# A change to a kernel

A Trainium2 kernel in Tile for eight cores. Each change is traced through the code before it is run; then its result is given, and at the end why.

## The inputs

From the reference program:

~~~python
kernel_name = 'mk_xattn_ffn_d1_seqx_r4_90013c'
~~~

The reference program's inputs, by name, type and shape, before any split over the cores:

~~~text
x: bfloat16 [4, 512, 512]
fside_BxS2xS2_0: bfloat16 [4, 512, 512]
ctx_1024: bfloat16 [4, 512, 256]
L0_ffn_gate_w: bfloat16 [8, 512]
L0_ffn_w1: bfloat16 [8, 512, 2048]
L0_ffn_b1: bfloat16 [8, 2048]
L0_ffn_w2: bfloat16 [8, 2048, 512]
L0_ffn_b2: bfloat16 [8, 512]
~~~

## The kernel

This version passes the check below.

~~~python
import concourse.bass as bass
import concourse.tile as tile
from concourse import mybir
from concourse.libnrt import CoreAddress, get_dma_mask_from_physical
from concourse.libnrt_rust import logical_to_physical_core_id
BF = mybir.dt.bfloat16
F16 = mybir.dt.float16
F32 = mybir.dt.float32
U32 = mybir.dt.uint32
U16 = mybir.dt.uint16
ALU = mybir.AluOpType
ACTF = mybir.ActivationFunctionType
AX = mybir.AxisListType
RND = 1536.0
EPS = 1e-6
LN_EPS = 1e-5
QMAX = 127.0
GROUPS = [list(range(8))]
PRE = 768
def input_shard_spec():
    return {
        "x": (("core_a", "core_b"), "hbm", None),
        "fside_BxS2xS2_0": (("core_a", "core_b"), None, None),
        "ctx_1024": (("core_a", "core_b"), None, None),
    }
def kernel(tc, ins, outs):
    nc = tc.nc
    x, guw, dw_in = ins["x"], ins["fside_BxS2xS2_0"], ins["ctx_1024"]
    gate_w, w1, b1, w2, b2 = (ins["L0_ffn_" + n] for n in ("gate_w", "w1", "b1", "w2", "b2"))
    out = outs[0]
    out_rows = out[:, :, :].rearrange("b s d -> (b s) d")
    V, S, G, PE = nc.vector, nc.scalar, nc.gpsimd, nc.tensor
    with tc.sbuf_pool(name="sb", bufs=1) as sb, tc.psum_pool(name="ps", bufs=7) as pp, \
            tc.psum_pool(name="pq", bufs=1) as pq:
        def T(shape, dt, name):
            return sb.tile(shape, dt, name=name)
        def P(shape, dt, name):
            return pp.tile(shape, dt, name=name, tag="ps")
        ident = T([128, 128], BF, "ident")
        identh = T([128, 128], F16, "identh")
        ones = T([128, 128], BF, "ones")
        xt = T([128, 2, 512], BF, "xt")
        w2s = [T([128, 16, 512], BF, f"w2s{k}") for k in range(2)]
        w = w2s[1][:, 0:4, :]
        wab = w2s[1][:, 4:8, :]
        wT = w2s[1][:, 8:12, :]
        dw = T([128, 4, 256], BF, "dw")
        gw = T([8, 512], BF, "gw")
        b1r = T([128, 128], BF, "b1r")
        w1p = T([128, 8, 4, PRE], BF, "w1p")
        gat = [T([128, 8, 512], BF, f"gat{t}") for t in range(2)]
        axp = T([128, 4], F32, "axp")
        amp = T([128, 2], F32, "amp")
        lgall = T([1, 8, 8], F32, "lgall")
        epsb = T([128, 1], F32, "epsb")
        dum = T([128, 1], F32, "dum")
        wrm = T([128, 512], BF, "wrm")
        wps = [pq.tile([128, 512], F32, name="wps", tag="pq")]
        def warm(n, cols=256):
            for _ in range(n):
                PE.matmul(wps[0][:, 0:cols], ones[:], wrm[:, 0:cols], start=True, stop=True)
        def dummy(func):
            S.activation(dum[:], epsb[:], func)
        with tc.manual_schedule():
            xr = x[0].rearrange("(t p) d -> p t d", p=128)
            wr = guw[0].rearrange("(k p j) d -> k p j d", k=2, p=128)
            nc.sync.dma_start(out=xt[:, 0, :], in_=xr[:, 0, :])
            nc.sync.dma_start(out=xt[:, 1, :], in_=xr[:, 1, :])
            for k in range(2):
                nc.sync.dma_start(out=w[:, 2 * k:2 * k + 2, :], in_=wr[k])
            nc.sync.dma_start(out=dw[:], in_=dw_in[0].rearrange("(t p) d -> p t d", p=128))
            nc.sync.dma_start(out=gw[:], in_=gate_w[:, :])
            nc.sync.dma_start(out=b1r[:], in_=b1[:, :].rearrange("e (t p) -> (e t) p", p=128))
            G.memset(ident[:], 0.0)
            G.affine_select(out=ident[:], in_=ident[:], compare_op=ALU.not_equal, fill=1.0, base=0,
                            pattern=[[-1, 128]], channel_multiplier=1)
            V.memset(epsb[:], LN_EPS)
            V.memset(ones[:], 1.0)
            V.memset(wrm[:], 1.0)
            dummy(ACTF.Sqrt)
        with tc.collective(replica_groups=GROUPS, sems=7,
                           shared_outs=[axp[:], amp[:], lgall[:], gat[0][:], gat[1][:]]) as cc, tc.manual_schedule():
            G.memset(gat[0][:], 0.0)
            G.memset(gat[1][:, 0:4, :], 0.0)
            V.tensor_copy(identh[:], ident[:])
            xn = T([128, 2, 512], BF, "xn")
            st = T([128, 2, 6], F32, "st")
            mv = T([128, 2, 2], F32, "mv")
            sd = T([128, 2], F32, "sd")
            rs = T([128, 2], F32, "rs")
            xnT = T([128, 2, 4, 128], BF, "xnT")
            amx = T([128, 2, 4], BF, "amx")
            axo = T([128, 4], F32, "axo")
            ptx = []
            def xtrans(t):
                ps = P([128, 4, 128], BF, f"ptx{t}")
                for c in range(4):
                    PE.transpose(ps[:, c, :], xn[:, t, c * 128:(c + 1) * 128], ident[:])
                ptx.append(ps)
            ptw = {}
            def wtrans(c):
                ps = P([128, 4, 128], BF, f"wt{c}")
                for t in range(4):
                    PE.transpose(ps[:, t, :], w[:, t, c * 128:(c + 1) * 128], ident[:])
                ptw[c] = ps
            def norm(dst, src, mvt, rst, t):
                V.tensor_scalar(dst[:, t, :], src[:, t, :], mvt[:, t, 0:1], rst[:, t:t + 1], ALU.subtract, ALU.mult)
            V.bn_stats(st[:, 0, :], xt[:, 0, :])
            V.bn_aggr(mv[:, 0, :], st[:, 0, :])
            S.activation(sd[:, 0:1], mv[:, 0, 1:2], ACTF.Sqrt, bias=epsb[:])
            V.bn_stats(st[:, 1, :], xt[:, 1, :])
            V.reciprocal(rs[:, 0:1], sd[:, 0:1])
            V.bn_aggr(mv[:, 1, :], st[:, 1, :])
            S.activation(wab[:, 0, :], w[:, 0, :], ACTF.Abs)
            S.activation(sd[:, 1:2], mv[:, 1, 1:2], ACTF.Sqrt, bias=epsb[:])
            norm(xn, xt, mv, rs, 0)
            V.reciprocal(rs[:, 1:2], sd[:, 1:2])
            norm(xn, xt, mv, rs, 1)
            aw = T([128, 4], F32, "aw")
            adw = T([128, 2], F32, "adw")
            adh = T([128, 2, 2], F32, "adh")
            dwT = T([128, 2, 512], BF, "dwT")
            ptd = []
            def dtr(c):
                if c == 0:
                    ps = P([128, 4, 128], BF, "dwt0")
                else:
                    ps = pq.tile([128, 4, 128], BF, name="dwt1", tag="pq")
                for t in range(4):
                    PE.transpose(ps[:, t, :], dw[:, t, :].rearrange("p (i j) -> p j i", j=2)[:, c, :], ident[:])
                ptd.append(ps)
            def xcopy(t):
                S.copy(xnT[:, t, :, :], ptx[t][:])
            def wcopy(c):
                S.copy(wT[:, c, :], ptw[c][:].rearrange("p t o -> p (t o)"))
            def maxrow(dst, src):
                V.tensor_reduce(dst, src, AX.X, ALU.max, apply_absolute_value=True)
            def absT(src, n, name):
                ps = P([128, n, 128], BF, name)
                for c in range(n):
                    PE.transpose(ps[:, c, :], src(c), ident[:])
                return ps
            for t in range(1, 4):
                S.activation(wab[:, t, :], w[:, t, :], ACTF.Abs)
            def swap(mine, theirs, sem):
                incs = set()
                for arm in tc.SwitchCoreId([mybir.EngineType.Pool], n=128):
                    r = arm.logical % 8
                    p = logical_to_physical_core_id(arm.logical - r + (r ^ 1), arm.node_id_4)
                    dst = CoreAddress.from_physical(p)
                    mask = get_dma_mask_from_physical(arm.pa.phys, p)
                    incs.add(mask.bit_count())
                    incs.add(get_dma_mask_from_physical(p, arm.pa.phys).bit_count())
                    cc.remote_dma(theirs[:], mine[:], remote_sem=sem, pid=dst.pnc, routing_id=dst.rid, dma_engine_mask=mask)
                assert len(incs) == 1
                return incs.pop()
            warm(8, 512)
            xtrans(0)
            wtrans(0)
            xtrans(1)
            wtrans(1)
            dtr(0)
            wcopy(0)
            for t in range(2):
                maxrow(amx[:, t, :], ptx[t][:])
            V.tensor_tensor(wab[:, 0:2, :], wab[:, 0:2, :], wab[:, 2:4, :], ALU.max)
            axr = T([128, 4], F32, "axr")
            V.scalar_tensor_tensor(axo[:], amx[:, 0, :], EPS, amx[:, 1, :], ALU.max, ALU.max)
            V.tensor_tensor(wab[:, 0, :], wab[:, 0, :], wab[:, 1, :], ALU.max)
            V.reciprocal(axr[:], axo[:])
            incx = swap(axr, axp, cc.sems[6])
            def preload(lo, hi, e0, e1):
                V.memset(w1p[:, e0:e1, 0, lo:lo + 1], 0.0)
                for e in range(e0, e1):
                    nc.sync.dma_start(out=w1p[:, e, :, lo:hi], in_=w1[e, :, lo:hi].rearrange("(c p) f -> p c f", p=128))
            preload(0, 256, 0, 8)
            preload(256, PRE, 0, 3)
            xcopy(0)
            wcopy(1)
            xcopy(1)
            S.copy(dwT[:, 0, :], ptd[0][:].rearrange("p t o -> p (t o)"))
            pwa = absT(lambda c: wab[:, 0, c * 128:(c + 1) * 128], 4, "pwa")
            for c in range(2, 4):
                wtrans(c)
            wcopy(2)
            V.tensor_reduce(aw[:], pwa[:], AX.X, ALU.max)
            def diag_s(dst, sc_, c):
                V.tensor_scalar(dst[:, c, :], ident[:], sc_[:, c:c + 1], None, ALU.mult)
            def diag_si(dst, sc_, c):
                V.tensor_scalar(dst[:, c, :], ident[:], sc_[:, c:c + 1], 1.0 / EPS, ALU.mult, ALU.min)
            q1 = T([128, 4], F32, "q1")
            r1 = T([128, 4], F32, "r1")
            s1 = T([128, 4], F32, "s1")
            s1i = T([128, 4], F32, "s1i")
            ds1 = T([128, 4, 128], BF, "ds1")
            ds1i = T([128, 4, 128], BF, "ds1i")
            cc.wait_inc(cc.sems[6], incx, acquire=[axp[:]])
            V.tensor_tensor(q1[:], axp[:], axr[:], ALU.min)
            V.scalar_tensor_tensor(r1[:], aw[:], EPS, q1[:], ALU.max, ALU.mult)
            S.activation(s1i[:], r1[:], ACTF.Sqrt)
            wcopy(3)
            dummy(ACTF.Silu)
            maxrow(adh[:, 0, 0:1], dwT[:, 0, 0:256])
            V.reciprocal(s1[:], s1i[:])
            for c in range(4):
                diag_si(ds1i, s1i, c)
            V.tensor_scalar(s1[:], s1[:], EPS, None, ALU.max)
            G.tensor_scalar(ds1[:, 3, :], ident[:], s1[:, 3:4], None, ALU.mult)
            for c in range(3):
                diag_s(ds1, s1, c)
            warm(4)
            wxn = {}
            def scaled(name, lhs, dsx, nch):
                ps = P([128, nch * 128], F32, name)
                for c in range(nch):
                    PE.matmul(ps[:, c * 128:(c + 1) * 128], lhs(c), dsx[:, c, :], start=True, stop=True)
                wxn[name] = ps
            rm = T([128, 6], F32, "rm")
            sc = T([128, 6], BF, "sc")
            scf = T([128, 6], F32, "scf")
            mm = T([128, 6], F32, "mm")
            qn = T([128, 6, 512], F16, "qn")
            xq = T([128, 4, 256], BF, "xq")
            wq = T([128, 4, 512], BF, "wq")
            order = [("x", 0, 0), ("x", 1, 1), ("w", 0, 2), ("w", 2, 3), ("w", 1, 4), ("w", 3, 5)]
            def lhs_of(kind, t):
                if kind == "x":
                    return lambda c: xnT[:, t, c, :]
                return lambda c: wT[:, c, t * 128:(t + 1) * 128]
            for kind, t, i in order:
                scaled(f"ws{i}", lhs_of(kind, t), ds1 if kind == "w" else ds1i, 4)
            def red(i):
                V.tensor_reduce(rm[:, i:i + 1], wxn[f"ws{i}"][:], AX.X, ALU.max, apply_absolute_value=True)
            def mkscale(i, n=2):
                V.tensor_scalar(sc[:, i:i + n], rm[:, i:i + n], EPS, 1.0 / QMAX, ALU.max, ALU.mult)
            def mkm(i, n=2):
                V.reciprocal(mm[:, i:i + n], sc[:, i:i + n])
                G.tensor_copy(scf[:, i:i + n], sc[:, i:i + n])
            def quant(i):
                S.activation(qn[:, i, :], wxn[f"ws{i}"][:], ACTF.Copy, bias=RND, scale=mm[:, i:i + 1])
            tp = {}
            def qtrans(i):
                ps = P([128, 4, 128], F16, f"qt{i}")
                for c in range(4):
                    PE.transpose(ps[:, c, :], qn[:, i, c * 128:(c + 1) * 128], identh[:])
                tp[i] = ps
            def qevac(i, dst, t):
                V.tensor_scalar(dst[:, :, t * 128:(t + 1) * 128], tp[i][:], RND, None, ALU.subtract)
            xd = T([128, 2, 512], BF, "xd")
            tx = {}
            def xdeq(t):
                V.tensor_scalar(xd[:, t, :], qn[:, t, :], RND, scf[:, t:t + 1], ALU.subtract, ALU.mult)
            def xqtrans(t):
                ps = P([128, 4, 128], BF, f"xqt{t}")
                for c in range(4):
                    PE.transpose(ps[:, c, :], xd[:, t, c * 128:(c + 1) * 128], ident[:])
                tx[t] = ps
            def xevac(t):
                V.tensor_copy(xq[:, :, t * 128:(t + 1) * 128], tx[t][:])
            junk = T([128, 2, 512], BF, "junk")
            wsa = T([128, 3, 512], BF, "wsa")
            def abs_(i):
                S.activation(wsa[:, i - 2, :], wxn[f"ws{i}"][:], ACTF.Abs)
            def max_(i):
                V.tensor_scalar(junk[:, i % 2, :], wsa[:, i - 2, :], 0.0, None, ALU.max, ALU.max, accum_out=rm[:, i:i + 1])
            for i in range(2, 5):
                abs_(i)
            red(0); red(1); mkscale(0)
            max_(2)
            mkm(0)
            quant(0); quant(1)
            warm(14)
            max_(3)
            mkscale(2)
            max_(4)
            mkm(2)
            quant(2); quant(3)
            mkscale(4, 1)
            xdeq(0)
            xqtrans(0)
            mkm(4, 1)
            quant(4)
            red(5)
            xdeq(1)
            qtrans(2)
            xqtrans(1)
            mkscale(5, 1)
            xevac(0)
            mkm(5, 1)
            quant(5)
            G.memset(gat[1][:, 4:8, :], 0.0)
            qevac(2, wq, 0)
            xevac(1)
            qtrans(3)
            qevac(3, wq, 2)
            hps = {}
            def half(j, k):
                hp = P([128, 256], F32, f"hp{j}{k}")
                o = j + 2 * k
                hps[j, k] = hp
                for t in range(2 if o == 0 else 1):
                    ts = slice(t * 128, (t + 1) * 128) if o == 0 else slice(0, 256)
                    for c in range(4):
                        PE.matmul(hp[:, ts], wq[:, c, o * 128:(o + 1) * 128], xq[:, c, ts], start=(c == 0), stop=(c == 3))
                    if o == 0 and t == 0:
                        qtrans(4)
            dtr(1)
            S.activation(wsa[:, 0, :], ptd[1][:].rearrange("p t o -> p (t o)"), ACTF.Abs)
            half(0, 0)
            qtrans(5)
            half(0, 1)
            adwe = T([128, 2], F32, "adwe")
            radw = T([128, 2], F32, "radw")
            qevac(4, wq, 1)
            maxrow(adh[:, 1, 0:1], dwT[:, 0, 256:512])
            qevac(5, wq, 3)
            half(1, 0)
            half(1, 1)
            aT = T([128, 2, 256], BF, "aT")
            sil = T([128, 2, 256], BF, "sil")
            amo = T([128, 2], F32, "amo")
            amoe = T([128, 2], F32, "amoe")
            for j in range(2):
                S.activation(sil[:, j, :], hps[j, 0][:], ACTF.Silu, scale=scf[:, 2 + 2 * j:3 + 2 * j])
                if j == 0:
                    S.copy(dwT[:, 1, :], ptd[1][:].rearrange("p t o -> p (t o)"))
                V.scalar_tensor_tensor(aT[:, j, :], hps[j, 1][:], scf[:, 3 + 2 * j:4 + 2 * j], sil[:, j, :],
                                       ALU.mult, ALU.mult)
                if j == 0:
                    V.scalar_tensor_tensor(adwe[:, 0:1], adh[:, 0, 0:1], EPS, adh[:, 1, 0:1], ALU.max, ALU.max)
                maxrow(amo[:, j:j + 1], aT[:, j, :])
                if j == 0:
                    V.tensor_scalar(junk[:, 0, :], wsa[:, 0, :], EPS, None, ALU.max, ALU.max, accum_out=adwe[:, 1:2])
            wps[0] = pq.tile([128, 512], F32, name="wps2", tag="pq")
            warm(7)
            dummy(ACTF.Sqrt)
            inc = swap(amo, amp, cc.sems[0])
            gp = P([128, 4, 8], BF, "gp")
            for c in range(4):
                PE.transpose(gp[:, c, :], gw[:, c * 128:(c + 1) * 128], ident[0:8, 0:8])
            gT = T([128, 4, 8], BF, "gT")
            gTf = T([128, 4, 8], F32, "gTf")
            b1p = P([128, 128], BF, "b1p")
            PE.transpose(b1p[:], b1r[:], ident[:])
            b1T = T([128, 8, 16], F32, "b1T")
            warm(4)
            V.reciprocal(radw[:], adwe[:])
            V.tensor_scalar(adwe[:], adwe[:], EPS * EPS, EPS, ALU.mult, ALU.max)
            V.tensor_tensor(amoe[:], adwe[:], amo[:], ALU.max)
            cc.wait_inc(cc.sems[0], inc, acquire=[amp[:]])
            q2 = T([128, 2], F32, "q2")
            s2 = T([128, 2], F32, "s2")
            s2i = T([128, 2], F32, "s2i")
            ds2 = T([128, 2, 128], BF, "ds2")
            ds2i = T([128, 2, 128], BF, "ds2i")
            for c in range(2):
                V.scalar_tensor_tensor(q2[:, c:c + 1], amp[:, c:c + 1], amoe[:, c:c + 1], radw[:, c:c + 1], ALU.max, ALU.mult)
            S.activation(s2[:], q2[:], ACTF.Sqrt)
            preload(256, PRE, 3, 8)
            S.activation(ds2[:, 1, :], ident[:], ACTF.Copy, scale=s2[:, 1:2])
            diag_s(ds2, s2, 0)
            V.reciprocal(s2i[:], s2[:])
            for c in range(2):
                diag_s(ds2i, s2i, c)
            S.copy(dum[0:1, :], gat[0][0:1, 0, 0:1])
            S.copy(dum[0:1, :], gat[1][0:1, 0, 0:1])
            S.copy(gT[:], gp[:])
            S.copy(gTf[:], gp[:])
            S.copy(b1T[:].rearrange("p e t -> p (e t)"), b1p[:])
            warm(3)
            rm2 = T([128, 6], F32, "rm2")
            sc2 = T([128, 6], BF, "sc2")
            scf2 = T([128, 6], F32, "scf2")
            mm2 = T([128, 6], F32, "mm2")
            qn2 = qn[:, :, 0:256]
            aq = T([128, 2, 256], BF, "aq")
            dq = T([128, 2, 512], BF, "dq")
            p2 = {}
            def scaled2(i0, lhs, dsx):
                ps = P([128, 2, 256], F32, f"w2s_{i0}")
                for k in range(2):
                    for c in range(2):
                        PE.matmul(ps[:, k, c * 128:(c + 1) * 128], lhs(k, c), dsx[:, c, :], start=True, stop=True)
                p2[i0] = ps
            def red2(i0):
                V.tensor_reduce(rm2[:, i0:i0 + 2], p2[i0][:], AX.X, ALU.max, apply_absolute_value=True)
            def mkscale2(i0, n):
                V.tensor_scalar(sc2[:, i0:i0 + n], rm2[:, i0:i0 + n], EPS, 1.0 / QMAX, ALU.max, ALU.mult)
            def mkm2(i0, n):
                V.reciprocal(mm2[:, i0:i0 + n], sc2[:, i0:i0 + n])
                G.tensor_copy(scf2[:, i0:i0 + n], sc2[:, i0:i0 + n])
            def quant2(i0):
                for k in range(2):
                    S.activation(qn2[:, i0 + k, :], p2[i0][:, k, :], ACTF.Copy, bias=RND, scale=mm2[:, i0 + k:i0 + k + 1])
            adqn = T([128, 2, 256], BF, "adqn")
            def adeq(k):
                V.tensor_scalar(adqn[:, k, :], qn2[:, k, :], RND, scf2[:, k:k + 1], ALU.subtract, ALU.mult)
            def atrans(k):
                ps = P([128, 2, 128], BF, f"a2t_{k}")
                for c in range(2):
                    PE.transpose(ps[:, c, :], adqn[:, k, c * 128:(c + 1) * 128], ident[:])
                V.tensor_copy(aq[:, :, k * 128:(k + 1) * 128], ps[:])
            scaled2(2, lambda k, c: dwT[:, c, k * 128:(k + 1) * 128], ds2)
            scaled2(4, lambda k, c: dwT[:, c, (k + 2) * 128:(k + 3) * 128], ds2)
            scaled2(0, lambda k, c: aT[:, c, k * 128:(k + 1) * 128], ds2i)
            yp0 = P([128, 512], F32, "yp0")
            yp1 = [P([128, 256], F32, f"yp1{h}") for h in range(2)]
            PE.matmul(yp0[:], ident[:], xt[:, 0, :], start=True, stop=False)
            for h in range(2):
                PE.matmul(yp1[h][:], ident[:], xt[:, 1, h * 256:(h + 1) * 256], start=True, stop=False)
            dqn = T([128, 4, 256], BF, "dqn")
            def ddeq(k):
                V.tensor_scalar(dqn[:, k, :], qn2[:, 2 + k, :], RND, scf2[:, 2 + k:3 + k], ALU.subtract, ALU.mult)
            def dtrans(k0):
                ps = P([128, 2, 2, 128], BF, f"dqt_{k0}")
                for k in range(2):
                    for c in range(2):
                        PE.transpose(ps[:, c, k, :], dqn[:, k0 + k, c * 128:(c + 1) * 128], ident[:])
                dtp[k0] = ps
            dtp = {}
            def devac(eng, k0):
                op = eng.copy if eng is S else eng.tensor_copy
                op(dq[:, :, k0 * 128:k0 * 128 + 256], dtp[k0][:].rearrange("p c k o -> p c (k o)"))
            ws2a = wsa
            def abs2(i0, b):
                S.activation(ws2a[:, b, :], p2[i0][:].rearrange("p k n -> p (k n)"), ACTF.Abs)
            def max2(i0, b, k):
                V.tensor_scalar(junk[:, k, 0:256], ws2a[:, b, k * 256:k * 256 + 256], 0.0, None, ALU.max, ALU.max,
                                accum_out=rm2[:, i0 + k:i0 + k + 1])
            red2(2)
            abs2(4, 0)
            abs2(0, 1)
            mkscale2(2, 2)
            mkm2(2, 2)
            quant2(2)
            max2(4, 0, 0)
            max2(4, 0, 1)
            mkscale2(4, 2)
            max2(0, 1, 0)
            mkm2(4, 2)
            quant2(4)
            max2(0, 1, 1)
            ddeq(0)
            mkscale2(0, 2)
            ddeq(1)
            mkm2(0, 2)
            quant2(0)
            ddeq(2)
            ddeq(3)
            warm(14)
            dtrans(0)
            dtrans(2)
            adeq(0)
            devac(V, 0)
            devac(S, 2)
            adeq(1)
            atrans(0)
            atrans(1)
            x1 = T([128, 2, 512], F32, "x1")
            st2 = T([128, 3, 6], F32, "st2")
            mv2 = T([128, 2, 2], F32, "mv2")
            sd2 = T([128, 2], F32, "sd2")
            rs2 = T([128, 2], F32, "rs2")
            xn2 = T([128, 2, 512], BF, "xn2")
            for j in range(2):
                PE.matmul(yp0[:], aq[:, j, 0:128], dq[:, j, :], start=False, stop=(j == 1))
            for h in range(2):
                for j in range(2):
                    PE.matmul(yp1[h][:], aq[:, j, 128:256], dq[:, j, h * 256:(h + 1) * 256], start=False, stop=(j == 1))
            x1b = T([128, 512], BF, "x1b")
            wrm2 = T([128, 8], BF, "wrm2")
            nmb = T([128, 1], BF, "nmb")
            rsb = T([128, 1], BF, "rsb")
            V.bn_stats(st2[:, 0, :], yp0[:])
            for h in range(2):
                S.copy(x1[:, 1, h * 256:(h + 1) * 256], yp1[h][:])
            S.copy(x1[:, 0, :], yp0[:])
            V.bn_stats(st2[:, 1, :], x1[:, 1, 0:256])
            G.tensor_copy(x1b[:], x1[:, 1, :])
            V.bn_aggr(mv2[:, 0, :], st2[:, 0, :])
            S.activation(sd2[:, 0:1], mv2[:, 0, 1:2], ACTF.Sqrt, bias=epsb[:])
            V.bn_stats(st2[:, 2, :], x1[:, 1, 256:512])
            V.bn_aggr(mv2[:, 1, :], st2[:, 1:3, :])
            V.reciprocal(rs2[:, 0:1], sd2[:, 0:1])
            V.memset(wrm2[:], 1.0)
            S.activation(sd2[:, 1:2], mv2[:, 1, 1:2], ACTF.Sqrt, bias=epsb[:])
            G.tensor_scalar(nmb[:], mv2[:, 1, 0:1], -1.0, None, ALU.mult)
            def norm2(t):
                norm(xn2, x1, mv2, rs2, t)
            norm2(0)
            with nc.allow_low_precision(reason="column sums for the router, rounded like xn2"):
                V.reciprocal(rsb[:], sd2[:, 1:2])
            V.reciprocal(rs2[:, 1:2], sd2[:, 1:2])
            dummy(ACTF.Gelu_apprx_tanh)
            PE.matmul(wps[0][:, 0:8], ones[:], wrm2[:], start=True, stop=True)
            warm(2)
            warm(1, 128)
            xsp = P([128, 4], F32, "xsp")
            for c in range(4):
                cs = slice(c * 128, (c + 1) * 128)
                PE.matmul(xsp[:, c:c + 1], xn2[:, 0, cs], ones[:, 0:1], start=True, stop=False)
                PE.matmul(xsp[:, c:c + 1], nmb[:].to_broadcast([128, 128]), rsb[:], start=False, stop=False)
                PE.matmul(xsp[:, c:c + 1], x1b[:, cs], rsb[:], start=False, stop=True)
            xs = T([128, 4], F32, "xs")
            V.tensor_copy(xs[:], xsp[:])
            norm2(1)
            xn2T = T([128, 4, 256], BF, "xn2T")
            x2t = [P([128, 2, 256], BF, f"x2t{i}") for i in range(2)]
            def x2trans(t, c):
                PE.transpose(x2t[c // 2][:, c % 2, t * 128:(t + 1) * 128], xn2[:, t, c * 128:(c + 1) * 128], ident[:])
            for c in range(3):
                x2trans(0, c)
            lp = P([1, 8], F32, "lp")
            for c in range(4):
                PE.matmul(lp[:], xs[:, c:c + 1], gTf[:, c, :], start=(c == 0), stop=(c == 3))
            lr = T([1, 8], F32, "lr")
            V.tensor_copy(lr[:], lp[:])
            inc = cc.remote_dma_broadcast_einops(lgall[:], lr[:], remote_sem=cc.sems[1], repeat="R p f -> S p R f")
            def touch(lo, cols):
                for e in range(8):
                    PE.matmul(wps[0][:, 0:cols], w1p[:, e, 0, lo:lo + 128], wrm[:, 0:cols], start=True, stop=True)
            x2trans(0, 3)
            warm(1, 192)
            x2trans(1, 0)
            x2trans(1, 1)
            V.tensor_copy(xn2T[:, 0:2, :], x2t[0][:])
            x2trans(1, 2)
            x2trans(1, 3)
            S.copy(xn2T[:, 2:4, :], x2t[1][:])
            touch(0, 128)
            touch(256, 64)
            Lp = P([128, 2, 8], F32, "Lp")
            for t in range(2):
                for c in range(4):
                    PE.matmul(Lp[:, t, :], xn2T[:, c, t * 128:(t + 1) * 128], gT[:, c, :], start=(c == 0), stop=(c == 3))
            cc.wait_inc(cc.sems[1], inc, acquire=[lgall[:]])
            lsum = T([1, 8], F32, "lsum")
            V.tensor_reduce(lsum[:], lgall[:].rearrange("p r e -> p e r"), AX.X, ALU.add)
            top = T([1, 8], F32, "top")
            V.max(top[:], lsum[:])
            idx = T([1, 8], U32, "idx")
            V.max_index(idx[:], top[:], lsum[:])
            first = [PRE, 0]
            w1s = [T([128, 4, 2048 - first[k]], BF, f"w1s{k}") for k in range(2)]
            b2s = T([128, 2, 512], BF, "b2s")
            b1s = T([128, 2, 16], F32, "b1s")
            ls = T([128, 2, 2], F32, "ls")
            es = []
            ep = []
            ev = []
            def load(eng, k):
                return eng.value_load(idx[0:1, k:k + 1], min_val=0, max_val=7)
            for k in range(2):
                es.append(load(nc.sync, k))
                src = w1[bass.ds(es[k], 1), :, :].rearrange("e (c p) f -> p (e c) f", p=128)
                cuts = [PRE, 1024, 1280, 1664, 2048] if k == 0 else [0, 512, 1024, 1536, 2048]
                for lo, hi in zip(cuts, cuts[1:]):
                    nc.sync.dma_start(out=w1s[k][:, :, lo - first[k]:hi - first[k]], in_=src[:, :, lo:hi])
                ev.append(load(nc.vector, k))
                V.tensor_copy(b1s[:, k, :], b1T[:, bass.ds(ev[k], 1), :].rearrange("p e t -> p (e t)"))
            for k in range(2):
                nc.sync.dma_start(out=b2s[:, k, :], in_=b2[bass.ds(es[k], 1), :].to_broadcast([128, 512]))
                src = w2[bass.ds(es[k], 1), :, :].rearrange("e (t p) d -> p (e t) d", p=128)
                for q in range(4):
                    nc.sync.dma_start(out=w2s[k][:, q * 4:(q + 1) * 4, :], in_=src[:, q * 4:(q + 1) * 4, :])
            hT = [T([128, 16, 256], BF, f"hT{k}") for k in range(2)]
            def hid(k, f):
                ps = P([128, 256], F32, f"fh{k}_{f}")
                for c in range(4):
                    if f * 128 < first[k]:
                        lhs = w1p[:, bass.ds(ep[k], 1), c, f * 128:(f + 1) * 128].rearrange("p e f -> p (e f)")
                    else:
                        lhs = w1s[k][:, c, f * 128 - first[k]:f * 128 - first[k] + 128]
                    PE.matmul(ps[:], lhs, xn2T[:, c, :], start=(c == 0), stop=(c == 3))
                S.activation(hT[k][:, f, :], ps[:], ACTF.Gelu_apprx_tanh, bias=b1s[:, k, f:f + 1])
            ep.append(load(nc.tensor, 0))
            for f in range(7):
                hid(0, f)
            L = T([128, 2, 8], F32, "L")
            V.tensor_copy(L[:], Lp[:])
            for k in range(2):
                V.tensor_copy(ls[:, :, k:k + 1], L[:, :, bass.ds(ev[k], 1)])
            for f in range(7, 16):
                hid(0, f)
            for f in range(16):
                hid(1, f)
            mx = T([128, 2], F32, "mx")
            V.tensor_tensor(mx[:], ls[:, :, 0], ls[:, :, 1], ALU.max)
            df = T([128, 2, 2], F32, "df")
            for k in range(2):
                V.tensor_tensor(df[:, :, k], ls[:, :, k], mx[:], ALU.subtract)
            ex = T([128, 2, 2], F32, "ex")
            S.activation(ex[:], df[:], ACTF.Exp)
            sm = T([128, 2], F32, "sm")
            V.tensor_tensor(sm[:], ex[:, :, 0], ex[:, :, 1], ALU.add)
            V.reciprocal(sm[:], sm[:])
            rw = T([128, 2, 2], F32, "rw")
            for k in range(2):
                V.tensor_tensor(rw[:, :, k], ex[:, :, k], sm[:], ALU.mult)
            for t in range(2):
                for k in range(2):
                    V.scalar_tensor_tensor(x1[:, t, :], b2s[:, k, :], rw[:, t, k:k + 1], x1[:, t, :], ALU.mult, ALU.add)
            fin = [T([128, 512], BF, f"fin{t}") for t in range(2)]
            acc = [T([128, 512], F32, f"acc{t}") for t in range(2)]
            ov = out_rows.rearrange("(r t p) d -> t p r d", t=2, p=128)
            def store(t, lo, hi):
                nc.sync.dma_start(out=ov[t][:, 0:1, lo:hi], in_=fin[t][:, lo:hi].rearrange("p (o d) -> p o d", o=1))
                nc.sync.dma_start(out=ov[t][:, 1:8, lo:hi], in_=gat[t][:, 1:8, lo:hi])
            def send(i, t, lo, hi, stored):
                for arm in tc.SwitchCoreId([mybir.EngineType.Pool, mybir.EngineType.SP], n=128):
                    r = arm.logical % 8
                    base = arm.logical - r
                    p0 = logical_to_physical_core_id(base, arm.node_id_4)
                    if r == 0:
                        total = 0
                        for q in range(1, 8):
                            pq_ = logical_to_physical_core_id(base + q, arm.node_id_4)
                            total += get_dma_mask_from_physical(pq_, p0).bit_count()
                        cc.wait_inc(cc.sems[2 + i], total, acquire=[gat[t][:, :, lo:hi]])
                        if stored:
                            store(t, *stored)
                    else:
                        dst = CoreAddress.from_physical(p0)
                        cc.remote_dma(gat[t][:, r, lo:hi], fin[t][:, lo:hi], remote_sem=cc.sems[2 + i], pid=dst.pnc,
                                      routing_id=dst.rid, dma_engine_mask=get_dma_mask_from_physical(arm.pa.phys, p0))
            def down(k, t, lo, hi):
                ps = P([128, hi - lo], F32, f"fy{k}{t}{lo}")
                for f in range(16):
                    PE.matmul(ps[:], hT[k][:, f, t * 128:(t + 1) * 128], w2s[k][:, f, lo:hi], start=(f == 0), stop=(f == 15))
                base, dst = (x1[:, t, lo:hi], acc[t]) if k == 0 else (acc[t][:, lo:hi], fin[t])
                V.scalar_tensor_tensor(dst[:, lo:hi], ps[:], rw[:, t, k:k + 1], base, ALU.mult, ALU.add)
            down(0, 0, 0, 512)
            down(0, 1, 0, 256)
            down(1, 0, 0, 512)
            send(0, 0, 0, 512, (0, 512))
            down(1, 1, 0, 256)
            send(1, 1, 0, 256, (0, 256))
            down(0, 1, 256, 384)
            down(1, 1, 256, 384)
            send(2, 1, 256, 384, None)
            down(0, 1, 384, 512)
            down(1, 1, 384, 512)
            send(3, 1, 384, 512, (256, 512))
~~~

## The check

Each version is built for the chip and then run in the instruction-level simulator with its race detector on. The run must end, and the outputs must be finite and agree with the reference within bounds. A version can fail by a data race, a semaphore race, a deadlock, NaN or inf, wrong values, a read of memory that it has not written, or a refusal by the build. The simulator fills memory that was never written with NaN and refuses most reads of bytes that still belong to an earlier tile. Tile gives a tile its slot at its first write; tiles of one tag take their slots in the order in which the code first writes them, while other ready work may be reordered; a deadlock over slots is found when the kernel is built.

## Change 1, to the kernel above

~~~diff
--- before.py
+++ after.py
@@ -44,12 +44,14 @@
         w = w2s[1][:, 0:4, :]
         wab = w2s[1][:, 4:8, :]
         wT = w2s[1][:, 8:12, :]
-        dw = T([128, 4, 256], BF, "dw")
+        dw = T([128, 2, 4, 128], BF, "dw")
         gw = T([8, 512], BF, "gw")
         b1r = T([128, 128], BF, "b1r")
         w1p = T([128, 8, 4, PRE], BF, "w1p")
         gat = [T([128, 8, 512], BF, f"gat{t}") for t in range(2)]
-        axp = T([128, 4], F32, "axp")
+        axp = T([128, 8], F32, "axp")
+        wm = [T([128, 514], BF, f"wm{k}") for k in range(2)]
+        wv = [T([128, 514], BF, f"wv{k}") for k in range(2)]
         amp = T([128, 2], F32, "amp")
         lgall = T([1, 8, 8], F32, "lgall")
         epsb = T([128, 1], F32, "epsb")
@@ -63,12 +65,14 @@
             S.activation(dum[:], epsb[:], func)
         with tc.manual_schedule():
             xr = x[0].rearrange("(t p) d -> p t d", p=128)
-            wr = guw[0].rearrange("(k p j) d -> k p j d", k=2, p=128)
             nc.sync.dma_start(out=xt[:, 0, :], in_=xr[:, 0, :])
             nc.sync.dma_start(out=xt[:, 1, :], in_=xr[:, 1, :])
-            for k in range(2):
-                nc.sync.dma_start(out=w[:, 2 * k:2 * k + 2, :], in_=wr[k])
-            nc.sync.dma_start(out=dw[:], in_=dw_in[0].rearrange("(t p) d -> p t d", p=128))
+            h = nc.sync.partition_id() % 2
+            wr = guw[0].rearrange("(k h p) d -> h p k d", k=2, h=2)
+            nc.sync.dma_start(out=w[:, 0:2, :], in_=wr[bass.ds(h, 1)].rearrange("h p k d -> p (h k) d"))
+            dr = dw_in[0].rearrange("(t p) (h i) -> h p t i", p=128, h=2)
+            for c, hc in enumerate((h, 1 - h)):
+                nc.sync.dma_start(out=dw[:, c, :, :], in_=dr[bass.ds(hc, 1)].rearrange("h p t i -> p (h t) i"))
             nc.sync.dma_start(out=gw[:], in_=gate_w[:, :])
             nc.sync.dma_start(out=b1r[:], in_=b1[:, :].rearrange("e (t p) -> (e t) p", p=128))
             G.memset(ident[:], 0.0)
@@ -78,8 +82,8 @@
             V.memset(ones[:], 1.0)
             V.memset(wrm[:], 1.0)
             dummy(ACTF.Sqrt)
-        with tc.collective(replica_groups=GROUPS, sems=7,
-                           shared_outs=[axp[:], amp[:], lgall[:], gat[0][:], gat[1][:]]) as cc, tc.manual_schedule():
+        with tc.collective(replica_groups=GROUPS, sems=9,
+                           shared_outs=[axp[:], amp[:], wv[0][:], wv[1][:], lgall[:], gat[0][:], gat[1][:]]) as cc, tc.manual_schedule():
             G.memset(gat[0][:], 0.0)
             G.memset(gat[1][:, 0:4, :], 0.0)
             V.tensor_copy(identh[:], ident[:])
@@ -98,11 +102,12 @@
                     PE.transpose(ps[:, c, :], xn[:, t, c * 128:(c + 1) * 128], ident[:])
                 ptx.append(ps)
             ptw = {}
-            def wtrans(c):
-                ps = P([128, 4, 128], BF, f"wt{c}")
-                for t in range(4):
-                    PE.transpose(ps[:, t, :], w[:, t, c * 128:(c + 1) * 128], ident[:])
-                ptw[c] = ps
+            def wtrans(q):
+                ps = P([128, 2, 2, 128], BF, f"wt{q}")
+                for c in range(2):
+                    for t in range(2):
+                        PE.transpose(ps[:, c, t, :], w[:, t, (2 * q + c) * 128:(2 * q + c + 1) * 128], ident[:])
+                ptw[q] = ps
             def norm(dst, src, mvt, rst, t):
                 V.tensor_scalar(dst[:, t, :], src[:, t, :], mvt[:, t, 0:1], rst[:, t:t + 1], ALU.subtract, ALU.mult)
             V.bn_stats(st[:, 0, :], xt[:, 0, :])
@@ -127,12 +132,12 @@
                 else:
                     ps = pq.tile([128, 4, 128], BF, name="dwt1", tag="pq")
                 for t in range(4):
-                    PE.transpose(ps[:, t, :], dw[:, t, :].rearrange("p (i j) -> p j i", j=2)[:, c, :], ident[:])
+                    PE.transpose(ps[:, t, :], dw[:, c, t, :], ident[:])
                 ptd.append(ps)
             def xcopy(t):
                 S.copy(xnT[:, t, :, :], ptx[t][:])
-            def wcopy(c):
-                S.copy(wT[:, c, :], ptw[c][:].rearrange("p t o -> p (t o)"))
+            def wcopy(q):
+                S.copy(wT[:, 2 * q:2 * q + 2, 0:256], ptw[q][:].rearrange("p c t o -> p c (t o)"))
             def maxrow(dst, src):
                 V.tensor_reduce(dst, src, AX.X, ALU.max, apply_absolute_value=True)
             def absT(src, n, name):
@@ -140,7 +145,7 @@
                 for c in range(n):
                     PE.transpose(ps[:, c, :], src(c), ident[:])
                 return ps
-            for t in range(1, 4):
+            for t in range(1, 2):
                 S.activation(wab[:, t, :], w[:, t, :], ACTF.Abs)
             def swap(mine, theirs, sem):
                 incs = set()
@@ -159,16 +164,18 @@
             wtrans(0)
             xtrans(1)
             wtrans(1)
+            ex = T([128, 8], F32, "ex1")
+            V.tensor_tensor(wab[:, 0, :], wab[:, 0, :], wab[:, 1, :], ALU.max)
+            pwa = absT(lambda c: wab[:, 0, c * 128:(c + 1) * 128], 4, "pwa")
             dtr(0)
             wcopy(0)
             for t in range(2):
                 maxrow(amx[:, t, :], ptx[t][:])
-            V.tensor_tensor(wab[:, 0:2, :], wab[:, 0:2, :], wab[:, 2:4, :], ALU.max)
-            axr = T([128, 4], F32, "axr")
-            V.scalar_tensor_tensor(axo[:], amx[:, 0, :], EPS, amx[:, 1, :], ALU.max, ALU.max)
-            V.tensor_tensor(wab[:, 0, :], wab[:, 0, :], wab[:, 1, :], ALU.max)
-            V.reciprocal(axr[:], axo[:])
-            incx = swap(axr, axp, cc.sems[6])
+            V.tensor_reduce(aw[:], pwa[:], AX.X, ALU.max)
+            V.scalar_tensor_tensor(ex[:, 0:4], amx[:, 0, :], EPS, amx[:, 1, :], ALU.max, ALU.max)
+            V.tensor_scalar(aw[:], aw[:], EPS, None, ALU.max)
+            V.reciprocal(ex[:, 4:8], aw[:])
+            incx = swap(ex, axp, cc.sems[6])
             def preload(lo, hi, e0, e1):
                 V.memset(w1p[:, e0:e1, 0, lo:lo + 1], 0.0)
                 for e in range(e0, e1):
@@ -179,35 +186,28 @@
             wcopy(1)
             xcopy(1)
             S.copy(dwT[:, 0, :], ptd[0][:].rearrange("p t o -> p (t o)"))
-            pwa = absT(lambda c: wab[:, 0, c * 128:(c + 1) * 128], 4, "pwa")
-            for c in range(2, 4):
-                wtrans(c)
-            wcopy(2)
-            V.tensor_reduce(aw[:], pwa[:], AX.X, ALU.max)
             def diag_s(dst, sc_, c):
                 V.tensor_scalar(dst[:, c, :], ident[:], sc_[:, c:c + 1], None, ALU.mult)
-            def diag_si(dst, sc_, c):
-                V.tensor_scalar(dst[:, c, :], ident[:], sc_[:, c:c + 1], 1.0 / EPS, ALU.mult, ALU.min)
-            q1 = T([128, 4], F32, "q1")
+            q1 = T([128, 8], F32, "q1")
             r1 = T([128, 4], F32, "r1")
             s1 = T([128, 4], F32, "s1")
             s1i = T([128, 4], F32, "s1i")
             ds1 = T([128, 4, 128], BF, "ds1")
             ds1i = T([128, 4, 128], BF, "ds1i")
             cc.wait_inc(cc.sems[6], incx, acquire=[axp[:]])
-            V.tensor_tensor(q1[:], axp[:], axr[:], ALU.min)
-            V.scalar_tensor_tensor(r1[:], aw[:], EPS, q1[:], ALU.max, ALU.mult)
-            S.activation(s1i[:], r1[:], ACTF.Sqrt)
-            wcopy(3)
+            V.tensor_tensor(q1[:, 0:4], axp[:, 0:4], ex[:, 0:4], ALU.max)
+            V.tensor_tensor(q1[:, 4:8], axp[:, 4:8], ex[:, 4:8], ALU.min)
+            V.tensor_tensor(r1[:], q1[:, 0:4], q1[:, 4:8], ALU.mult)
+            S.activation(s1[:], r1[:], ACTF.Sqrt)
             dummy(ACTF.Silu)
             maxrow(adh[:, 0, 0:1], dwT[:, 0, 0:256])
-            V.reciprocal(s1[:], s1i[:])
-            for c in range(4):
-                diag_si(ds1i, s1i, c)
             V.tensor_scalar(s1[:], s1[:], EPS, None, ALU.max)
             G.tensor_scalar(ds1[:, 3, :], ident[:], s1[:, 3:4], None, ALU.mult)
             for c in range(3):
                 diag_s(ds1, s1, c)
+            V.reciprocal(s1i[:], s1[:])
+            for c in range(4):
+                diag_s(ds1i, s1i, c)
             warm(4)
             wxn = {}
             def scaled(name, lhs, dsx, nch):
@@ -215,14 +215,14 @@
                 for c in range(nch):
                     PE.matmul(ps[:, c * 128:(c + 1) * 128], lhs(c), dsx[:, c, :], start=True, stop=True)
                 wxn[name] = ps
-            rm = T([128, 6], F32, "rm")
-            sc = T([128, 6], BF, "sc")
-            scf = T([128, 6], F32, "scf")
-            mm = T([128, 6], F32, "mm")
+            rm = T([128, 4], F32, "rm")
+            sc = T([128, 4], BF, "sc")
+            scf = T([128, 4], F32, "scf")
+            scv = T([128, 2], F32, "scv")
+            mm = T([128, 4], F32, "mm")
             qn = T([128, 6, 512], F16, "qn")
             xq = T([128, 4, 256], BF, "xq")
-            wq = T([128, 4, 512], BF, "wq")
-            order = [("x", 0, 0), ("x", 1, 1), ("w", 0, 2), ("w", 2, 3), ("w", 1, 4), ("w", 3, 5)]
+            order = [("w", 0, 0), ("w", 1, 1), ("x", 0, 2), ("x", 1, 3)]
             def lhs_of(kind, t):
                 if kind == "x":
                     return lambda c: xnT[:, t, c, :]
@@ -244,12 +244,14 @@
                 for c in range(4):
                     PE.transpose(ps[:, c, :], qn[:, i, c * 128:(c + 1) * 128], identh[:])
                 tp[i] = ps
-            def qevac(i, dst, t):
-                V.tensor_scalar(dst[:, :, t * 128:(t + 1) * 128], tp[i][:], RND, None, ALU.subtract)
+            def msg(m):
+                return m[:, 0:512].rearrange("p (c o) -> p c o", c=4)
+            def qevac(k):
+                V.tensor_scalar(msg(wm[k]), tp[k][:], RND, None, ALU.subtract)
             xd = T([128, 2, 512], BF, "xd")
             tx = {}
             def xdeq(t):
-                V.tensor_scalar(xd[:, t, :], qn[:, t, :], RND, scf[:, t:t + 1], ALU.subtract, ALU.mult)
+                V.tensor_scalar(xd[:, t, :], qn[:, 2 + t, :], RND, scf[:, 2 + t:3 + t], ALU.subtract, ALU.mult)
             def xqtrans(t):
                 ps = P([128, 4, 128], BF, f"xqt{t}")
                 for c in range(4):
@@ -259,61 +261,59 @@
                 V.tensor_copy(xq[:, :, t * 128:(t + 1) * 128], tx[t][:])
             junk = T([128, 2, 512], BF, "junk")
             wsa = T([128, 3, 512], BF, "wsa")
-            def abs_(i):
-                S.activation(wsa[:, i - 2, :], wxn[f"ws{i}"][:], ACTF.Abs)
-            def max_(i):
-                V.tensor_scalar(junk[:, i % 2, :], wsa[:, i - 2, :], 0.0, None, ALU.max, ALU.max, accum_out=rm[:, i:i + 1])
-            for i in range(2, 5):
-                abs_(i)
-            red(0); red(1); mkscale(0)
-            max_(2)
-            mkm(0)
-            quant(0); quant(1)
-            warm(14)
-            max_(3)
-            mkscale(2)
-            max_(4)
-            mkm(2)
-            quant(2); quant(3)
-            mkscale(4, 1)
-            xdeq(0)
-            xqtrans(0)
-            mkm(4, 1)
-            quant(4)
-            red(5)
-            xdeq(1)
-            qtrans(2)
-            xqtrans(1)
-            mkscale(5, 1)
-            xevac(0)
-            mkm(5, 1)
-            quant(5)
-            G.memset(gat[1][:, 4:8, :], 0.0)
-            qevac(2, wq, 0)
-            xevac(1)
-            qtrans(3)
-            qevac(3, wq, 2)
+            def abs_(i, b):
+                S.activation(wsa[:, b, :], wxn[f"ws{i}"][:], ACTF.Abs)
+            def max_(i, b):
+                V.tensor_scalar(junk[:, i % 2, :], wsa[:, b, :], 0.0, None, ALU.max, ALU.max, accum_out=rm[:, i:i + 1])
             hps = {}
             def half(j, k):
                 hp = P([128, 256], F32, f"hp{j}{k}")
-                o = j + 2 * k
                 hps[j, k] = hp
-                for t in range(2 if o == 0 else 1):
-                    ts = slice(t * 128, (t + 1) * 128) if o == 0 else slice(0, 256)
-                    for c in range(4):
-                        PE.matmul(hp[:, ts], wq[:, c, o * 128:(o + 1) * 128], xq[:, c, ts], start=(c == 0), stop=(c == 3))
-                    if o == 0 and t == 0:
-                        qtrans(4)
+                src = msg((wm, wv)[j][k])
+                for c in range(4):
+                    PE.matmul(hp[:], src[:, c, :], xq[:, c, :], start=(c == 0), stop=(c == 3))
+            red(0)
+            abs_(1, 1)
+            mkscale(0, 1)
+            abs_(3, 2)
+            mkm(0, 1)
+            G.tensor_copy(wm[0][:, 512:514], sc[:, 0:1].to_broadcast([128, 2]))
+            quant(0)
+            max_(1, 1)
+            mkscale(1, 1)
+            red(2)
+            mkm(1, 1)
+            G.tensor_copy(wm[1][:, 512:514], sc[:, 1:2].to_broadcast([128, 2]))
+            quant(1)
+            max_(3, 2)
+            mkscale(2, 2)
+            warm(10)
+            qtrans(0)
+            qevac(0)
+            incw = [swap(wm[0], wv[0], cc.sems[7])]
+            mkm(2, 2)
+            quant(2)
+            quant(3)
+            qtrans(1)
+            qevac(1)
+            incw.append(swap(wm[1], wv[1], cc.sems[8]))
+            G.memset(gat[1][:, 4:8, :], 0.0)
+            maxrow(adh[:, 1, 0:1], dwT[:, 0, 256:512])
+            xdeq(0)
+            xqtrans(0)
+            xevac(0)
+            xdeq(1)
+            xqtrans(1)
             dtr(1)
             S.activation(wsa[:, 0, :], ptd[1][:].rearrange("p t o -> p (t o)"), ACTF.Abs)
-            half(0, 0)
-            qtrans(5)
-            half(0, 1)
+            xevac(1)
             adwe = T([128, 2], F32, "adwe")
             radw = T([128, 2], F32, "radw")
-            qevac(4, wq, 1)
-            maxrow(adh[:, 1, 0:1], dwT[:, 0, 256:512])
-            qevac(5, wq, 3)
+            half(0, 0)
+            half(0, 1)
+            for k in range(2):
+                cc.wait_inc(cc.sems[7 + k], incw[k], acquire=[wv[k][:]])
+                G.tensor_copy(scv[:, k:k + 1], wv[k][:, 512:513])
             half(1, 0)
             half(1, 1)
             aT = T([128, 2, 256], BF, "aT")
@@ -321,10 +321,10 @@
             amo = T([128, 2], F32, "amo")
             amoe = T([128, 2], F32, "amoe")
             for j in range(2):
-                S.activation(sil[:, j, :], hps[j, 0][:], ACTF.Silu, scale=scf[:, 2 + 2 * j:3 + 2 * j])
+                S.activation(sil[:, j, :], hps[j, 0][:], ACTF.Silu, scale=(scf, scv)[j][:, 0:1])
                 if j == 0:
                     S.copy(dwT[:, 1, :], ptd[1][:].rearrange("p t o -> p (t o)"))
-                V.scalar_tensor_tensor(aT[:, j, :], hps[j, 1][:], scf[:, 3 + 2 * j:4 + 2 * j], sil[:, j, :],
+                V.scalar_tensor_tensor(aT[:, j, :], hps[j, 1][:], (scf, scv)[j][:, 1:2], sil[:, j, :],
                                        ALU.mult, ALU.mult)
                 if j == 0:
                     V.scalar_tensor_tensor(adwe[:, 0:1], adh[:, 0, 0:1], EPS, adh[:, 1, 0:1], ALU.max, ALU.max)
@@ -354,7 +354,7 @@
             ds2 = T([128, 2, 128], BF, "ds2")
             ds2i = T([128, 2, 128], BF, "ds2i")
             for c in range(2):
-                V.scalar_tensor_tensor(q2[:, c:c + 1], amp[:, c:c + 1], amoe[:, c:c + 1], radw[:, c:c + 1], ALU.max, ALU.mult)
+                V.scalar_tensor_tensor(q2[:, c:c + 1], amp[:, 1 - c:2 - c], amoe[:, c:c + 1], radw[:, c:c + 1], ALU.max, ALU.mult)
             S.activation(s2[:], q2[:], ACTF.Sqrt)
             preload(256, PRE, 3, 8)
             S.activation(ds2[:, 1, :], ident[:], ACTF.Copy, scale=s2[:, 1:2])
~~~

### Trace

1. Hunks in order.
   - `dw` becomes [128,2,4,128], `axp` [128,8], and `wm`, `wv` are added as [128,514] bf16 pairs.
   - Loads take one half of `guw` by `h`, and `dw` as own half then other half.
   - Semaphores go 7 to 9, and `wv` joins `shared_outs`.
   - `wtrans`, `wcopy`, `dtr` and the `wab` loop shrink to two row tiles.
   - `pwa` moves before `dtr(0)`. The first swap sends `ex`, and the `s1`/`s1i` arithmetic is reordered.
   - `rm`, `sc`, `scf`, `mm` go to 4 columns. `wq` goes, `scv` comes, and `order` has four entries.
   - The quantising section is rewritten with two swaps on `sems[7]`, `sems[8]`. `half` reads `wm` or `wv`.
   - `Silu` and the product take `scf` or `scv`, and `q2` reads `amp[:, 1 - c:2 - c]`.

2. Do both cores of a pair hold the same `guw`? The spec shards `x` by `("core_a","core_b")` and then `"hbm"`, while `guw` and `dw_in` are sharded only by the first two. Cores that differ only in `hbm` therefore share weights. The old code already exchanged activation maxima with `r ^ 1`, which fits that pair. `h = nc.sync.partition_id() % 2` must differ between r and r^1, and does if partition_id follows the logical number. The body of `partition_id` is not printed, nor is the arithmetic behind `1 - h`.

3. Load shapes. `"(k h p) d -> h p k d"` with k=2, h=2 gives p=128. Row = k·256 + h·128 + p, so slot 0 is gate and slot 1 is up. The slice by `bass.ds(h, 1)` becomes `p (h k) d` = [128,2,512], equal to `w[:, 0:2, :]`. The h dimension has size 1, the same form as `"e (c p) f -> p (e c) f"` elsewhere. `dr` gives [128,4,128] into `dw[:, c, :, :]`, also equal. Hidden column h·128+i of `dw` matches row h·128+p of gate and up.

4. Are unwritten bytes of the weight views read? `w` and `wab` use only t=0,1. `wcopy(q)` writes `wT[:, 2*q:2*q + 2, 0:256]` from [p,c,(t o)], so q=0,1 fill all four c. `lhs_of("w", t)` reads columns t·128 for t=0,1, ending at 256. Columns 256:512 are never read.

5. Space: four tiles of 1028 B pad to 1056 each, 4224 in all. `wq` returns 4096 B and `scv` adds 32. `ex1` replaces `axr`, and `axp` and `q1` stay inside 32 B. Growth is 160 B. Adding up the tiles of the old kernel gives about 205,600 B per partition against about 212,800, leaving about 7 KB. The unused `axo` resembles `adw`, a tile that is never accessed.

6. First swap. Own `ex[:, 0:4]` is max|x| floored by EPS, and `ex[:, 4:8]` is 1/max(aw,EPS) over the own half of rows. Combining by `max` on 0:4 and `min` on 4:8 gives the joint maximum and the reciprocal of the joint maximum. `r1` = ax/aw and `s1` = sqrt(r1), floored, with `s1i` its reciprocal. Formerly `s1i` was sqrt(aw/ax), `s1` its reciprocal, with a cap of 1/EPS on `ds1i`. The two agree up to rounding. `ds1` still goes to w and `ds1i` to x.

7. PSUM slots, tag "ps", seven: ptx0, wt0, ptx1, wt1, pwa, dwt0, ws0. It is enough that slots come free in this order: for tile 8, ws1, ptx0, read by `maxrow` and `xcopy(0)`; for ws2 wt0 (`wcopy(0)`), for ws3 ptx1 (`xcopy(1)`), and for qt0 wt1 (`wcopy(1)`). For qt1 it is pwa (the `aw` reduce) and for xqt0 dwt0 (copy to `dwT`). For xqt1 it is ws0 (`red(0)`, `quant(0)`). For hp00 it is ws1 (`abs_(1, 1)`, `quant(1)`), for hp01 ws2 (`red(2)`, `quant(2)`), for hp10 ws3 (`abs_(3, 2)`, `quant(3)`), and for hp11 qt0 (`qevac(0)`). For gp, b1p and w2s_2 it is qt1, xqt0 and xqt1. All those readers stand earlier in the code and wait on nothing later. Pool "pq" has wps, then dwt1, then wps2. The last use of wps is `warm(10)`, before `dtr(1)`, and both dwt1 readers precede wps2.

8. Could the engine queues form a cycle? PE waits at `pwa` for one Vector max, which needs only the two Abs activations and earlier Vector work. At `qtrans(0)` PE needs `quant(0)`, whose `mm` comes from `red(0)`. Vector's `qevac(0)` stands after `mkscale(2, 2)`, whose inputs are `red(2)` and `max_(3, 2)`, both of PE work already issued. GpSimd does the first `swap` after both tail copies, then `scf[:, 2:4]`, then the second swap. `qevac(1)` depends on Vector, Scalar and PE, and on no GpSimd work after the first `swap`. No cycle appears.

9. Across cores: `half(1, 0)` waits for the peer's message. The peer's two sends precede its own `wait_inc` on 7 and 8, so both can always be sent. Semaphores used are 0, 1, 2–5, 6, 7, 8, nine in all, each with one wait per core. The count comes from the same mask function in both directions, asserted single-valued.

10. Is a message complete when sent, and safe when it lands? `qevac(k)` writes 0:512 and `G.tensor_copy(wm[k][:, 512:514], ...)` the last two, and nothing writes `wm` later. `wv` is in `shared_outs`, has no local writer, and its only readers follow `acquire=[wv[k][:]]`. Each of these tiles has a name, and so an address, of its own in pool `sb`. The Trainium skill's DMA page warns that a semaphore shared by two transfers in flight can pass early. Here `sems[7]` and `sems[8]` keep the two apart.

11. Indices in the quantised part. Entries 0,1 are gate and up, 2,3 are x tiles. `xdeq` reads `qn[:, 2 + t, :]` and `scf[:, 2 + t:3 + t]`, written by `mkm(2, 2)`. `max_(1, 1)` and `max_(3, 2)` read the wsa slots their Abs wrote. `rm` columns 0 to 3 are all written before their `mkscale`. `half(j, k)` multiplies [128, c, 128] by `xq[:, c, :]`, one accumulation group per bank. The scale sent is bf16 `sc`, the value from which `mm` was taken, so `scv` equals the peer's `scf`.

12. Legality: GpSimd touches only SBUF in the new copies. `scalar_tensor_tensor` has one PSUM tensor, `hps`, with `sil` in SBUF. Quantised integers up to 127 are exact in bf16.

13. Second stage. Chunk 0 is the own half and chunk 1 the other, so the peer's chunk c sits at `1 - c`, which `amp[:, 1 - c:2 - c]` reads. `adwe` column 0 comes from `dwT[:, 0]`, column 1 from dwt1, in the same order. `aq` and `dq` share the permutation, so the sum over hidden units is unchanged apart from order.

14. Name reuse: `h` is rebound by `for h in range(2)` only after the loads. `ex` is rebound later as tile "ex", while the first is named "ex1".

15. No fault was found. The riskiest new access is PE's read of `wv`, closed by `cc.wait_inc(cc.sems[7 + k], incw[k], acquire=[wv[k][:]])`. What remains unseen is the value and arithmetic of `partition_id`. The forecast is a pass.

Verdict before the run: it passes the check (chance of passing: 79 in 100).

### Result

The version passed the check.

## Why change 1 passed

A near version read memory that it had not written, or went out of bounds:

~~~text
concourse.bass_interp.WorkerFailure: Worker process crashed during simulation: 1 (exit code 1), 2 (exit code 1), 3 (exit code 1), 4 (exit code 1), 5 (exit code 1), 6 (exit code 1), 7 (exit code 1), 8 (exit code 1)
Worker 1 raised RuntimeError: Attempt to read data for sbuf tensor wm0_116 (id: 19) accessed memory that's partially uninitialized
(The other workers' errors are in this exception's `raised`, and on stderr.)
~~~

From that version to this one:

~~~diff
--- before.py
+++ after.py
@@ -278,5 +278,5 @@
             abs_(3, 2)
             mkm(0, 1)
-            G.tensor_copy(wm[0][:, 512:513], sc[:, 0:1])
+            G.tensor_copy(wm[0][:, 512:514], sc[:, 0:1].to_broadcast([128, 2]))
             quant(0)
             max_(1, 1)
@@ -284,5 +284,5 @@
             red(2)
             mkm(1, 1)
-            G.tensor_copy(wm[1][:, 512:513], sc[:, 1:2])
+            G.tensor_copy(wm[1][:, 512:514], sc[:, 1:2].to_broadcast([128, 2]))
             quant(1)
             max_(3, 2)
~~~

Each weight message is a whole tile: `swap(wm[0], wv[0], cc.sems[7])` issues `cc.remote_dma(theirs[:], mine[:], ...)`, which reads all 514 columns of `wm[k]`. `qevac(k)` writes only `m[:, 0:512]`, so the scale tail must supply columns 512 and 513. `G.tensor_copy(wm[0][:, 512:514], sc[:, 0:1].to_broadcast([128, 2]))` does, and likewise for `wm[1]`.

The near version wrote `wm[0][:, 512:513]` alone. Column 513 had no writer, although of the tail the receiver uses only `wv[k][:, 512:513]`. The message, "Attempt to read data for sbuf tensor wm0_116 ... partially uninitialized", names that tile; the send is the refused read, being the only access that covers column 513. The deciding rule is the check's own: unwritten memory may as a rule not be read by `cc.remote_dma`, even where the value is never used.

On arrival, `cc.wait_inc(cc.sems[7 + k], incw[k], acquire=[wv[k][:]])` holds no engine; it makes this core's later reads of `wv[k]` wait for the count: the `scv` copies and the matmuls of `half(1, k)`. Each message has its own semaphore, both sends precede every dependent read, and nothing rewrites `wm[k]` afterwards.

On a chip. No chip run of this version is shown, and a pass in the simulator leaves that open.

The trace in hindsight. The forecast was right. Step 10 decided it: it split the 514 columns into 0:512 from `qevac(k)` and "the last two" from the GpSimd copies, exactly what the near version lacked. The 160 B growth of step 5 recounts correctly.

Step 9 is false in "each with one wait per core": `sems[2 + i]`, that is 2 to 5, get their `cc.wait_inc` only in the arm `if r == 0`; the other arms send. Step 1 is false in listing `dtr` among what shrinks to two row tiles: it still loops `for t in range(4)`, and only its source changes, to `dw[:, c, t, :]`.

Steps 2 and 15 rested on the unprinted `partition_id` and the arithmetic of `1 - h`, and step 2 inferred from the spec that paired cores share weights. The pass settles these for the simulator: the halves are complementary and the values agree.

To carry over. When a change packs a payload and a scale into one tile and sends it whole, check that the local writers together cover every column the send reads, including padding that the receiver ignores.
